# A change to a kernel

A Trainium2 kernel in raw Bass. Each change is traced through the code before it is run; then its result is given, and at the end why.

## The inputs

The reference program's inputs, by name, type and shape:

~~~text
L0_attn_x: float32 [8, 256, 128]
L0_attn_gamma: float32 [128]
L0_attn_beta: float32 [128]
L0_attn_w_qkv: float32 [384, 128]
L0_ffn_wq: float32 [128, 128]
L0_ffn_wk: float32 [32, 128]
L0_ffn_wv: float32 [32, 128]
L0_ffn_wo: float32 [128, 128]
L0_ffn_q_gain: float32 [16]
L0_ffn_k_gain: float32 [4]
L0_ffn_fc_s1: float32 [8, 128, 64]
L0_ffn_fc_s2: float32 [8, 512, 64]
L0_ffn_fc_mix: float32 [8, 512, 128]
L0_ffn_fc_logits: float32 [8]
L0_ffn_pj_s1: float32 [8, 512, 64]
L0_ffn_pj_s2: float32 [8, 128, 64]
L0_ffn_pj_mix: float32 [8, 128, 512]
L0_ffn_pj_logits: float32 [8]
~~~

## The kernel

This version passes the check below. Parts that the changes do not touch are left out, as marked.

~~~python
from contextlib import ExitStack
import concourse.bass as bass
from concourse import mybir
F32 = mybir.dt.float32
BF16 = mybir.dt.bfloat16
U32 = mybir.dt.uint32
ALU = mybir.AluOpType
ACT = mybir.ActivationFunctionType
AX_X = mybir.AxisListType.X
P = 128
BATCH, SEQ, E = 8, 256, 128
HEADS, KV_HEADS, D = 16, 4, 8
GROUPS, QUADS = 4, 4
STRIP = 32
STRIPS = SEQ // STRIP
STREAMS = 4
TURNS = BATCH // STREAMS
TILES = SEQ // P
NHT = TILES * (HEADS + KV_HEADS)
ROWS = 3 * STRIP
MROWS = ROWS + QUADS
HID, BLK, BANK, TOPK = 512, 64, 8, 2
NB_IN = {"fc": E // BLK, "pj": HID // BLK}
SCALE = float(D) ** -0.5
LN_EPS, RMS_EPS = 1e-5, 1e-6
CONSTS = {}
# ... lines 27 to 31 left out
CONST_COLS = _at
def score_units():
    units = []
    for s in (7, 6, 5, 4):
        units += [[(s, 0, 2, 0)], [(s, 2, 2, 0)]]
    units += [[(3, 0, 4, 0)], [(2, 0, 4, 0)], [(1, 0, 4, 0), (0, 0, 4, 256)]]
    return units
def prob_units():
    units = []
    for a, b in ((0, None), (1, 7), (2, 6), (3, 5)):
        for g in (0, 2):
            unit = [(a, g, 2, 0)]
            if b is not None:
                unit.append((b, g, 2, 2 * (SEQ - STRIP * a)))
            units.append(unit)
    units.append([(4, 0, 4, 0)])
    return units
S_UNITS, P_UNITS = score_units(), prob_units()
NS, NP = len(S_UNITS), len(P_UNITS)
S_RING, T_RING, P_RING = 3, 2, 4
BLOCK_TICKS = 14
CORES = 2 * STREAMS
T_START = 3
UNIT_AT = {0: 0, 1: 1, 2: 2, 4: 3, 5: 4, 7: 5, 8: 6, 10: 7, 11: 8}
PRODUCT_AT = {3: 0, 6: 1, 9: 2, 12: 3, 13: 4}
T_TICKS = 14
S_USES = NS + 1
_SPLIT = [(0, "act", "high"), (1, "dve", "resid"), (1, "sp", "rows_high"), (2, "act", "mid"), (3, "sp", "rows_mid"),
          (3, "dve", "low"), (4, "sp", "rows_low"), (7, "dve", "bd_q"), (8, "dve", "bd_k0"),
          (9, "act", "bd_k1_0"), (10, "act", "bd_k1_1"), (11, "act", "bd_k1_2"), (12, "act", "bd_k1_3")]
CHAINS = {
    "front": [(0, "sp", "load"), (2, "dve", "ln_stats"), (2, "pool", "ln_root"), (3, "dve", "ln_out"), (3, "pe", "tr"),
              (4, "dve", "xt"), (4, "pe", "proj"), (5, "pe", "proj_v"), (6, "act", "vbd")]
             + [(5 + t, e, s) for t, e, s in _SPLIT],
    "middle": [(0, "pe", "perm"), (1, "dve", "residual"), (1, "dve", "ln_stats"), (1, "pool", "ln_root"), (2, "dve", "ln_out"),
               (2, "act", "squares"), (3, "dve", "rms_var"), (3, "pool", "rms_root"), (4, "dve", "rms_hat"), (4, "pe", "tr"),
               (5, "act", "xt"), (5, "pe", "proj_tok"), (6, "act", "tok_copy"), (6, "pe", "proj_v"), (7, "act", "vbd"),
               (7, "dve", "head_sums"), (7, "pool", "head_root"), (11, "dve", "head_norm"), (11, "pool", "rope_cos"),
               (12, "dve", "rope_sin"), (12, "pool", "rope_add"), (13, "pe", "tr_qk")]
              + [(14 + t, e, s) for t, e, s in _SPLIT],
    "end": [(0, "pe", "wo"), (1, "dve", "residual"), (1, "act", "squares"), (1, "pool", "sum2"), (2, "dve", "rms_var"),
            (2, "pool", "rms_root"), (3, "dve", "rms_hat"), (3, "pe", "tr"), (4, "act", "xt"), (4, "pe", "fc0"),
            (5, "act", "relu0"), (5, "pool", "square0"), (5, "pe", "fc1"), (6, "act", "relu1"), (6, "pool", "square1"),
            (7, "pe", "pj"), (8, "dve", "last_sum"), (8, "dve", "ln_stats"), (8, "pool", "ln_root"), (9, "dve", "ln_out"),
            (10, "sp", "store")],
    "fold": [(0, "pe", "s1_tr"), (1, "dve", "s1_copy")]
            + [(m + t, e, f"{s}{m}") for m in range(2 * TOPK) for t, e, s in ((1, "pe", "mix"), (2, "act", "copy_a"), (2, "dve", "copy_b"), (3, "sp", "roll"))]
            + [(7, "pe", "fold_fc"), (8, "sp", "negatives"), (9, "pe", "fold_pj"), (10, "dve", "fold_copy"), (10, "pe", "fold_end")],
}
BD_K1 = ("bd_k1_0", "bd_k1_1", "bd_k1_2", "bd_k1_3")
FRONT_STEPS = ("perm", "tr", "proj", "proj_v", "proj_tok", "tr_qk", "wo", "fc0", "fc1", "pj")
class Schedule:
    def __init__(self, chains, maxima, products):
        self.maxima, self.products = maxima, products
        steps = [(start + t, n, i, engine, step, (kind, q)) for n, (start, kind, q) in enumerate(chains)
# ... lines 87 to 89 left out
        self.count, self.use, taken, used = {}, {}, {}, [0, 0]
# ... lines 91 to 97 left out
    def maxima_at(self, tick):
        return [(i, core, tick - start) for i, (start, core) in enumerate(self.maxima) if 0 <= tick - start <= NS + 1]
    def products_at(self, tick):
        return [(i, core, UNIT_AT.get(tick - start), PRODUCT_AT.get(tick - start))
                for i, (start, core) in enumerate(self.products) if 0 <= tick - start < T_TICKS]
    def at(self, tick, engine):
        return [(step, key) for t, _, _, e, step, key in self.steps if t == tick and e == engine]
PROLOGUE = Schedule([(0, "front", 0), (9, "front", 1), (10, "fold", 0)], [(20, CORES)], [])
LOOP = Schedule([(0, "front", 2), (BLOCK_TICKS, "front", 3)]
                + [((q + 1) * BLOCK_TICKS + T_START, "middle", q) for q in range(STREAMS)]
                + [((q + 5) * BLOCK_TICKS + T_START, "end", q) for q in range(STREAMS)]
                + [(5 * BLOCK_TICKS + 11, "front", 0), (6 * BLOCK_TICKS + 10, "front", 1)],
                [(n * BLOCK_TICKS, n + 1) for n in range(CORES)],
                [(n * BLOCK_TICKS + (T_START if n else 0), n) for n in range(CORES)])
def keys_of(s):
    return STRIP * (s + 1)
def queries_of(s):
    return SEQ - STRIP * s
def build(nc, io, out):
    with ExitStack() as ctx:
        def sb(name, shape, dt=F32):
            return ctx.enter_context(nc.sbuf_tensor(name, shape, dt))
        def psum(name, shape, dt=F32):
            return ctx.enter_context(nc.psum_tensor(name, shape, dt))
        def sem(name):
            return ctx.enter_context(nc.semaphore(name))
        front = psum("front", [P, 2, 512])
        score = psum("score", [P, S_RING, 512])
        score_t = psum("score_t", [P, T_RING, 512])
        pv_bank = psum("pv_bank", [P, 512])
        cst = sb("cst", [P, CONST_COLS])
        def const(name):
            return cst[:, CONSTS[name][0]:CONSTS[name][1]]
        setup_ctx = ExitStack()
        def ts(name, shape, dt=F32):
            return setup_ctx.enter_context(nc.sbuf_tensor(name, shape, dt))
# ... lines 134 to 145 left out
        w_fc = sb("w_fc", [P, HID])
        w_pj = sb("w_pj", [P, 4, P])
        minus_half = sb("minus_half", [P, NHT])
        k_bd = [[sb(f"k_bd{q}_{n}", [MROWS, GROUPS * STRIPS, P], BF16) for n in range(2)] for q in range(STREAMS)]
        v_bd = [sb(f"v_bd{q}", [P, STRIPS, GROUPS, STRIP]) for q in range(STREAMS)]
        def per_stream(name, shape, dt=F32):
            return [sb(f"{name}{q}", shape, dt) for q in first_streams]
        def streams():
            return {
                "x_in": per_stream("x_in", [P, TILES, E]), "x_hat": per_stream("x_hat", [P, TILES, E]),
                "x1": per_stream("x1_", [P, TILES, E]), "y1": per_stream("y1_", [P, TILES, E]), "x2": per_stream("x2_", [P, TILES, E]),
                "x_t": per_stream("x_t", [P, SEQ]), "y_t": per_stream("y_t", [P, SEQ]),
                "q_rows": per_stream("q_rows", [MROWS, 2, GROUPS, SEQ], BF16),
                "k_rows": per_stream("k_rows", [ROWS, GROUPS, SEQ], BF16),
                "q_bd": per_stream("q_bd", [ROWS, GROUPS * STRIPS, P], BF16),
                "bn": per_stream("bn", [P, TILES, 6]), "mv": per_stream("mv", [P, TILES, 2]),
                "var_ln": per_stream("var_ln", [P, TILES]), "rstd_ln": per_stream("rstd_ln", [P, TILES]),
                "sumsq": per_stream("sumsq", [P, TILES]), "var_rms": per_stream("var_rms", [P, TILES]),
                "rstd_rms": per_stream("rstd_rms", [P, TILES])}
        first_streams = (0, 1)
        S = streams()
        parts = sb("parts", [P, 3, 2 * SEQ], BF16)
        qk_res = sb("qk_res", [P, 2 * SEQ])
        k_rows_p1 = sb("k_rows_p1", [ROWS, GROUPS, SEQ], BF16)
        gain_in = ts("gain_in", [P, HEADS + KV_HEADS])
        w_raw = ts("w_raw", [P, 5, P])
        wkv_raw = ts("wkv_raw", [2 * KV_HEADS * D, P])
        wo_perm = ts("wo_perm", [P, P])
        logits = ts("logits", [1, 2, BANK])
        top_v = ts("top_v", [1, 2, 8])
# ... lines 176 to 185 left out
        fc_s1_t = [ts(f"fc_s1_t{k}", [BLK, P]) for k in range(TOPK)]
        pj_s1_t = [ts(f"pj_s1_t{k}", [BLK, HID]) for k in range(TOPK)]
        twice = [ts(f"twice{m}", [BLK, 2, 1024]) for m in range(2)]
        rolled = [ts(f"rolled{m}", [BLK, 1024]) for m in range(4)]
        setup_ctx.close()
        first_streams = (2, 3)
        for name, tiles in streams().items():
            S[name] += tiles
        x_in, x_hat, x1, y1, x2, x_t, y_t = (S[n] for n in ("x_in", "x_hat", "x1", "y1", "x2", "x_t", "y_t"))
        q_rows, k_rows, q_bd = (S[n] for n in ("q_rows", "k_rows", "q_bd"))
        bn, mv, var_ln, rstd_ln, sumsq, var_rms, rstd_rms = (S[n] for n in ("bn", "mv", "var_ln", "rstd_ln", "sumsq", "var_rms", "rstd_rms"))
        junk = sb("junk", [P, E])
        qk_tok, qk_sq, qk_n = (sb(n, [P, NHT * D]) for n in ("qk_tok", "qk_sq", "qk_n"))
        qk_c, qk_s = qk_tok, qk_sq
        head_ss, head_var, head_rr, head_rg = (sb(n, [P, NHT]) for n in ("head_ss", "head_var", "head_rr", "head_rg"))
        rot = sb("rot", [P, 2 * SEQ])
        relu = sb("relu", [P, 2 * SEQ])
        hid_t = sb("hid_t", [P, 4, SEQ])
        mx = sb("mx", [P, GROUPS, STRIPS])
        mx_parts = sb("mx_parts", [P, 2, GROUPS * STRIPS], BF16)
        mx_t = sb("mx_t", [2 * GROUPS * STRIPS, P], BF16)
        probs = sb("probs", [P, P_RING, 512])
        rden = sb("rden", [P, SEQ])
        cst_in, wqkv_in, w_in, affine_in, gain_done, logit_in, bank_in = (sem(n) for n in (
            "cst_in", "wqkv_in", "w_in", "affine_in", "gain_in_done", "logit_in", "bank_in"))
        top_done, exp_done, coef_done, coefp_done, coefb_done = (sem(n) for n in ("top_done", "exp_done", "coef_done", "coefp_done", "coefb_done"))
        wqkv_tr, wo_ready, w_tr, w_ready, b16_ready, neg_in = (sem(n) for n in ("wqkv_tr", "wo_ready", "w_tr", "w_ready", "b16_ready", "neg_in"))
        s1_tr, s1_ready, mixed, read_a, read_b, folded, fold_read = (sem(n) for n in ("s1_tr", "s1_ready", "mixed", "read_a", "read_b", "folded", "fold_read"))
# ... lines 214 to 216 left out
        def tsem(name):
            s = sem(name)
            turn_sems.append(s)
            return s
# ... lines 221 to 224 left out
        loaded = [tsem(f"loaded{q}") for q in range(STREAMS)]
        front_full = [tsem("front0_full"), tsem("front1_full")]
        front_read = [tsem("front0_read"), tsem("front1_read")]
        rows_q0, rows_k0, rows_p1, stored = (tsem(n) for n in ("rows_q0", "rows_k0", "rows_p1", "stored"))
        s_done, s_read, m_ready, m_in = (tsem(n) for n in ("s_done", "s_read", "m_ready", "m_in"))
        t_done, p_ready, pv_done, y_ready = (tsem(n) for n in ("t_done", "p_ready", "pv_done", "y_ready"))
        dve_order = tsem("dve_order")
        def flat(tile):
            return tile[:].rearrange("p t e -> p (t e)")
        def source(key):
            return "proj" if key[0] == "front" else "tr_qk"
        members = []
        def sync_setup(sp):
            sp.dma_start(logits[:, 0, :], io["fc_logits"].rearrange("(a b) -> a b", a=1)).then_inc(logit_in, 16)
            sp.dma_start(logits[:, 1, :], io["pj_logits"].rearrange("(a b) -> a b", a=1)).then_inc(logit_in, 16)
            sp.dma_start(cst[:], io["consts"]).then_inc(cst_in, 16)
            for q in range(2):
                sp.dma_start(x_in[q][:], io["x"][q].rearrange("(t p) e -> p t e", p=P)).then_inc(loaded[q], 16)
            sp.dma_start(w_raw[:, 0:3, :], io["w_qkv"].rearrange("(s p) e -> p s e", p=P)).then_inc(wqkv_in, 16)
            sp.dma_start(gamma[:], io["gamma"].rearrange("(a b) -> a b", b=1)).then_inc(affine_in, 16)
            sp.dma_start(beta[:], io["beta"].rearrange("(a b) -> a b", b=1)).then_inc(affine_in, 16)
            sp.dma_start(w_raw[:, 3, :], io["wq"]).then_inc(w_in, 16)
            sp.dma_start(w_raw[:, 4, :], io["wo"]).then_inc(w_in, 16)
# ... lines 248 to 269 left out
        def sync_negatives(sp):
            sp.wait_ge(b16_ready, 1)
            for q in range(STREAMS):
                for n in range(2):
                    src = negsel[ROWS:MROWS, :].rearrange("p (o n) -> p o n", o=1).to_broadcast([QUADS, GROUPS * STRIPS, P])
                    sp.dma_start(k_bd[q][n][ROWS:MROWS, :, :], src).then_inc(neg_in, 16)
        def pool_setup(pool):
            nc.gpsimd.memset(minus_half[:], -0.5).then_inc(pool_set, 1)
            for q in range(STREAMS):
                nc.gpsimd.memset(v_bd[q][:], 0.0).then_inc(pool_set, 1)
            pool.wait_ge(pool_set, 1 + STREAMS)
        def scalar_setup(act):
            act.wait_ge(coef_done, 1)
            nc.scalar.activation(coef_tmp[:, 1, :], coef_tmp[:, 0, :], ACT.Exp).then_inc(exp_done, 1)
            act.wait_ge(pool_set, 1 + STREAMS)
        def vector_setup(dve):
            n_chain = [0]
            def link(ins):
                n_chain[0] += 1
                ins.then_inc(set_chain, 1)
                dve.wait_ge(set_chain, n_chain[0])
# ... lines 291 to 310 left out
            for w, dst in ((0, wq_t), (1, wk_t)):
                nc.vector.tensor_copy(dst[:].rearrange("p (j c g) -> p j g c", j=4, c=D),
                                      tr[:, w, :].rearrange("p (j g c) -> p j g c", j=4, g=4))
            nc.vector.tensor_copy(wv_t[0][:], tr[:, 2, :]).then_inc(w_ready, 1)
            dve.wait_ge(w_in, 64)
            nc.vector.tensor_copy(wo_perm[:].rearrange("p (g j c) -> p j g c", g=4, j=4),
                                  w_raw[:, 4, :].rearrange("p (j g c) -> p j g c", j=4, g=4)).then_inc(wo_ready, 1)
        def vector_fold(dve, step):
            if step == "s1_copy":
                dve.wait_ge(w_tr, 1)
                nc.vector.tensor_copy(wqk_t[:, 0:P], score[:, 0, 0:128])
                nc.vector.tensor_copy(wqk_t[:, P:P + 32], score[:, 0, 128:160])
                for g in range(GROUPS):
                    nc.vector.tensor_copy(wv_t[1][:].rearrange("p (j g c) -> p j g c", j=4, g=4)[:, :, g, :],
                                          score[:, 0, 160:192].rearrange("p (j c) -> p j c", j=4))
                nc.vector.tensor_copy(wo_t[:], score[:, 0, 256:384]).then_inc(w_ready, 1)
                dve.wait_ge(coefp_done, 1)
                nc.vector.tensor_copy(coef_b[:], score[0:BLK, 2, 0:4]).then_inc(coefb_done, 1)
                dve.wait_ge(s1_tr, 1)
                for k in range(TOPK):
                    nc.vector.tensor_copy(fc_s1_t[k][:], pv_bank[0:BLK, k * P:(k + 1) * P])
                    ins = nc.vector.tensor_copy(pj_s1_t[k][:], score_t[0:BLK, k, :])
                ins.then_inc(s1_ready, 1)
                dve.wait_ge(coefb_done, 1)
            elif step == "fold_copy":
                dve.wait_ge(folded, 2)
                nc.vector.tensor_copy(w_fc[:], score[:, 2, :])
                nc.vector.tensor_copy(w_pj[:].rearrange("p t n -> p (t n)"), pv_bank[:]).then_inc(fold_read, 1)
                for name, full in (("cos", cos_t), ("sin", sin_t)):
                    for t in range(TILES):
                        one = const(name)[:, t * D:(t + 1) * D].rearrange("p (o c) -> p o c", o=1)
                        nc.vector.tensor_copy(full[:, t * P:(t + 1) * P].rearrange("p (h c) -> p h c", c=D),
                                              one.to_broadcast([P, HEADS, D]))
                        nc.vector.tensor_copy(full[:, SEQ + t * 32:SEQ + (t + 1) * 32].rearrange("p (h c) -> p h c", c=D),
                                              one.to_broadcast([P, KV_HEADS, D]))
                dve.wait_ge(gain_done, 32)
                for at, h, src in ((0, HEADS, gain_in[:, 0:HEADS]), (TILES * HEADS, KV_HEADS, gain_in[:, HEADS:])):
                    ins = nc.vector.tensor_copy(gain[:, at:at + TILES * h].rearrange("p (t h) -> p t h", t=TILES),
                                                src.rearrange("p (o h) -> p o h", o=1).to_broadcast([P, TILES, h]))
                ins.then_inc(fold_read, 1)
                dve.wait_ge(fold_read, 2)
            else:
                m = int(step[-1])
                dve.wait_ge(mixed, m + 1)
                if m >= 2:
                    dve.wait_ge(roll_in[m - 2], 16)
                for rep in range(2):
                    ins = nc.vector.tensor_scalar(twice_at(m, 1, rep), mixed_at(m, 1), coef_b[:, m:m + 1], None, ALU.mult)
                ins.then_inc(read_b, 1)
        def scalar_fold(act, step):
            m = int(step[-1])
            act.wait_ge(coefb_done, 1)
            act.wait_ge(mixed, m + 1)
            if m >= 2:
                act.wait_ge(roll_in[m - 2], 16)
            for rep in range(2):
                ins = nc.scalar.activation(twice_at(m, 0, rep), mixed_at(m, 0), ACT.Copy, scale=coef_b[:, m:m + 1])
            ins.then_inc(read_a, 1)
        def sync_fold(sp, step):
            if step == "negatives":
                return sync_negatives(sp)
            m = int(step[-1])
            sp.wait_ge(read_a, m + 1)
            sp.wait_ge(read_b, m + 1)
            n_in = NB_IN["fc"] if m < 2 else NB_IN["pj"]
            shift = (members[m] % n_in) * (1024 // n_in)
            both = twice[m % 2][:].rearrange("p a n -> p (a n)")
            sp.dma_start(rolled[m][:], both[:, bass.ds(shift, 1024)]).then_inc(roll_in[m], 16)
        def mix_bank(m, half):
            return (score if m % 2 == 0 else score_t)[0:BLK, half, :]
        def mixed_at(m, half):
            if m < 2:
                return mix_bank(m, half).rearrange("p (g t e) -> p g t e", g=2, t=4)
            return mix_bank(m, half).rearrange("p (g e) -> p g e", g=8)
        def twice_at(m, half, rep):
            if m < 2:
                return twice[m % 2][:, rep, :].rearrange("p (g t h e) -> p g t h e", g=2, t=4, h=2)[:, :, :, half, :]
            return twice[m % 2][:, rep, :].rearrange("p (g h e) -> p g h e", g=8, h=2)[:, :, half, :]
        def tensor_setup(pe):
# ... lines 390 to 392 left out
            for s in range(3):
                mm = pe.transpose(front[:, 0, s * P:(s + 1) * P], w_raw[:, s, :], ident)
            mm.then_inc(wqkv_tr, 1)
            pe.wait_ge(coef_done, 2)
            pe.matmul(score[0:BLK, 2, 0:4], const("ones")[0:1, :], coef[:].rearrange("p a b -> p (a b)"),
# ... lines 398 to 401 left out
            pe.wait_ge(wo_ready, 1)
            pe.transpose(score[:, 0, 256:384], wo_perm[:], ident).then_inc(w_tr, 1)
            pe.wait_ge(w_ready, 1)
        def tensor_fold(pe, step):
# ... lines 406 to 408 left out
            elif step == "s1_tr":
                pe.wait_ge(bank_in, 16 * 12)
                for k in range(TOPK):
                    pe.transpose(pv_bank[0:BLK, k * P:(k + 1) * P], fc_s1_sb[k][:], ident)
                    for t in range(4):
                        mm = pe.transpose(score_t[0:BLK, k, t * P:(t + 1) * P], pj_s1_sb[k][:, t, :], ident)
                mm.then_inc(s1_tr, 1)
            elif step == "fold_fc":
                pe.wait_ge(coefb_done, 1)
                for k in range(TOPK):
                    pe.wait_ge(roll_in[k], 16)
                    for g in range(2):
                        mm = pe.matmul(score[BLK * g:BLK * g + BLK, 2, :], fc_s1_t[k][:, BLK * g:BLK * g + BLK],
                                       rolled[k][:, g * 512:(g + 1) * 512], start=(k == 0), stop=(k == 1), skip_group_check=True)
                mm.then_inc(folded, 1)
            elif step == "fold_pj":
                for k in range(TOPK):
                    pe.wait_ge(roll_in[2 + k], 16)
                    for g in range(8):
                        t, h = divmod(g, 2)
                        mm = pe.matmul(pv_bank[BLK * h:BLK * h + BLK, t * P:(t + 1) * P],
                                       pj_s1_t[k][:, BLK * g:BLK * g + BLK], rolled[2 + k][:, g * P:(g + 1) * P],
                                       start=(k == 0 and t == 0), stop=(k == 1), skip_group_check=True)
                mm.then_inc(folded, 1)
            else:
                m = int(step[-1])
                w, k = divmod(m, TOPK)
                if m == 0:
                    pe.wait_ge(w_ready, 2)
                elif m == 1:
                    pe.wait_ge(s1_ready, 1)
                else:
                    pe.wait_ge(read_a, m - 1)
                    pe.wait_ge(read_b, m - 1)
                for half in range(2):
                    rows = slice(BLK * half, BLK * half + BLK)
                    for g in range(NB_IN["fc"] if w == 0 else NB_IN["pj"]):
                        if w == 0:
                            for t in range(4):
                                mm = pe.matmul(mix_bank(m, half)[:, (g * 4 + t) * BLK:(g * 4 + t + 1) * BLK],
                                               fc_mix_sb[k][rows, t, :].rearrange("p (d g) -> p g d", g=2)[:, g, :],
                                               fc_s2_sb[k][rows, t, :], start=True, stop=True)
                        else:
                            mm = pe.matmul(mix_bank(m, half)[:, g * BLK:(g + 1) * BLK],
                                           pj_mix_sb[k][rows, :].rearrange("p (d g) -> p g d", g=8)[:, g, :],
                                           pj_s2_sb[k][rows, :], start=True, stop=True)
                mm.then_inc(mixed, 1)
        def sync_program(sp, plan, x_rows, o_rows):
            for tick in range(plan.ticks):
                for step, key in plan.at(tick, "sp"):
                    kind, q = key
                    n = plan.count[step, key]
                    if kind == "fold":
                        sync_fold(sp, step)
                    elif step == "load":
                        if plan.products and q < 2:
                            sp.wait_ge(y_ready, STREAMS + q + 1)
                        if plan.products:
                            sp.dma_start(x_in[q][:], x_rows[q]).then_inc(loaded[q], 16)
                    elif step == "store":
                        sp.wait_ge(done["ln_out"], plan.count["ln_out", key])
                        sp.dma_start(o_rows[q], x2[q][:]).then_inc(stored, 16)
                    else:
                        name, moves = {
                            "rows_high": ("high", ((q_rows, 0, 0, 0), (q_rows, 0, 1, 0), (k_rows, 0, 0, 0), (k_rows, 0, 2, 0))),
# ... lines 474 to 487 left out
                for i, core, u in plan.maxima_at(tick):
                    if u == NS + 1:
                        sp.wait_ge(s_read, (i + 1) * S_USES)
                        for j in range(QUADS):
                            sp.dma_start(q_rows[core % STREAMS][ROWS + j:ROWS + j + 1].rearrange("p a g (s n) -> p (a g s) n", n=STRIP),
                                         mx_t[:, STRIP * j:STRIP * j + STRIP]).then_inc(m_in, 16)
            sp.wait_ge(m_in, 64 * len(plan.maxima))
            if plan.products:
                sp.wait_ge(stored, 16 * STREAMS)
        def pool_program(pool, plan):
            for tick in range(plan.ticks):
                for step, key in plan.at(tick, "pool"):
                    kind, q = key
                    if step == "ln_root":
                        pool.wait_ge(done["ln_stats"], plan.count["ln_stats", key])
                        nc.gpsimd.tensor_tensor(rstd_ln[q][:], var_ln[q][:], minus_half[:, 0:TILES], ALU.pow).then_inc(done[step], 1)
                    elif step == "rms_root":
                        pool.wait_ge(done["rms_var"], plan.count["rms_var", key])
                        nc.gpsimd.tensor_tensor(rstd_rms[q][:], var_rms[q][:], minus_half[:, 0:TILES], ALU.pow).then_inc(done[step], 1)
                    elif step == "head_root":
                        pool.wait_ge(done["head_sums"], plan.count["head_sums", key])
                        nc.gpsimd.tensor_tensor(head_rr[:], head_var[:], minus_half[:], ALU.pow).then_inc(done[step], 1)
                    elif step == "rope_cos":
                        pool.wait_ge(done["head_norm"], plan.count["head_norm", key])
                        nc.gpsimd.tensor_tensor(qk_c[:], qk_n[:], cos_t[:], ALU.mult).then_inc(done[step], 1)
                    elif step == "rope_add":
                        pool.wait_ge(done["rope_cos"], plan.count["rope_cos", key])
                        pool.wait_ge(done["rope_sin"], plan.count["rope_sin", key])
                        nc.gpsimd.tensor_tensor(rot[:, SEQ:].rearrange("p (a c g) -> p a g c", c=D, g=4),
                                                qk_c[:, 0:SEQ].rearrange("p (a g c) -> p a g c", g=4, c=D),
                                                qk_s[:, 0:SEQ].rearrange("p (a g c) -> p a g c", g=4, c=D), ALU.add)
                        keys = [t[:, SEQ:].rearrange("p (a o c) -> p a o c", o=1, c=D).to_broadcast([P, 2 * QUADS, GROUPS, D]) for t in (qk_c, qk_s)]
                        nc.gpsimd.tensor_tensor(rot[:, 0:SEQ].rearrange("p (a c g) -> p a g c", c=D, g=4), keys[0], keys[1], ALU.add).then_inc(done[step], 1)
                    elif step == "sum2":
                        bank, n = plan.use["wo", key]
                        pool.wait_ge(front_read[bank], n)
                        nc.gpsimd.tensor_tensor(flat(x1[q]), flat(x2[q]), flat(y1[q]), ALU.add).then_inc(done[step], 1)
                    else:
                        half = int(step[-1])
                        bank, n = plan.use[f"fc{half}", key]
                        pool.wait_ge(front_read[bank], n)
                        nc.gpsimd.tensor_tensor(hid_t[:, 2 * half:2 * half + 2, :].rearrange("p h n -> p (h n)"), relu[:], relu[:], ALU.mult).then_inc(done[step], 1)
        def scalar_program(act, plan):
            for tick in range(plan.ticks):
                for step, key in plan.at(tick, "act"):
# ... lines 533 to 538 left out
                    elif step == "squares":
                        if kind == "middle":
                            src = y1[q]
                            act.wait_ge(done["ln_out"], plan.count["ln_out", key])
                        else:
                            src = x2[q]
                            bank, use = plan.use["wo", key]
                            act.wait_ge(front_read[bank], use)
                        for t in range(TILES):
                            if TILES * (n - 1) + t:
# ... lines 549 to 561 left out
                    elif step == "vbd":
                        bank, use = plan.use["proj_v", key]
                        act.wait_ge(front_full[bank], use)
                        for j in range(QUADS):
                            r = slice(STRIP * j, STRIP * j + STRIP)
                            ins = nc.scalar.activation(v_bd[q][r, :, :, D * j:D * j + D],
                                                       front[r, bank, 0:SEQ].rearrange("p (s g c) -> p s g c", g=4, c=D), ACT.Copy)
                        ins.then_inc(front_read[bank], 1)
                    elif step == "high":
                        bank, use = plan.use[source(key), key]
                        act.wait_ge(front_full[bank], use)
                        if n > 1:
                            act.wait_ge(rows_q0, 48 * (n - 1))
                            act.wait_ge(rows_k0, 48 * (n - 1))
                            act.wait_ge(rows_p1, 96 * (n - 1))
                        nc.scalar.activation(parts[:, 0, :], front[:, bank, :], ACT.Copy).then_inc(done[step], 1)
                    elif step == "mid":
                        bank, use = plan.use[source(key), key]
                        act.wait_ge(front_read[bank], use)
                        nc.scalar.activation(parts[:, 1, :], qk_res[:], ACT.Copy).then_inc(done[step], 1)
                    else:
# ... lines 583 to 585 left out
                        if half:
                            act.wait_ge(done["square0"], n)
                        elif n > 1:
                            act.wait_ge(done["square1"], n - 1)
                        nc.scalar.activation(relu[:], front[:, bank, :], ACT.Relu).then_inc(front_read[bank], 1)
                for i, core, u, _ in plan.products_at(tick):
                    if u is not None:
                        n = i * NP + u
                        act.wait_ge(t_done, n + 1)
                        if n >= P_RING:
                            c, v = divmod(n - P_RING, NP)
                            act.wait_ge(pv_done, c * 5 + v // 2 + 1)
                        nc.scalar.activation(probs[:, n % P_RING, :], score_t[:, n % T_RING, :], ACT.Exp, scale=SCALE).then_inc(p_ready, 1)
                for step, key in plan.at(tick, "act"):
                    if step in BD_K1:
# ... lines 601 to 607 left out
        def vector_program(dve, plan):
            n_order = [0]
            def link(ins):
                n_order[0] += 1
                ins.then_inc(dve_order, 1)
                dve.wait_ge(dve_order, n_order[0])
            def step_of(step, key):
                kind, q = key
                if kind == "fold":
                    vector_fold(dve, step)
                elif step == "ln_stats":
                    if kind == "front":
                        dve.wait_ge(loaded[q], 16)
                        src = x_in[q]
                    else:
                        src = x1[q]
                    for t in range(TILES):
                        ins = nc.vector.bn_stats(bn[q][:, t, :], src[:, t, :])
                    link(ins)
# ... lines 627 to 630 left out
                elif step == "ln_out":
                    src, dst = {"front": (x_in, x_hat), "middle": (x1, y1), "end": (x1, x2)}[kind]
                    dve.wait_ge(done["ln_root"], plan.count["ln_root", key])
                    for t in range(TILES):
                        ins = nc.vector.tensor_scalar(dst[q][:, t, :], src[q][:, t, :], mv[q][:, t, 0:1], rstd_ln[q][:, t:t + 1],
                                                      ALU.subtract, ALU.mult)
                    ins.then_inc(done[step], 1)
                elif step == "rms_var":
                    dve.wait_ge(done["squares"], TILES * plan.count["squares", key])
                    nc.vector.tensor_scalar(var_rms[q][:], sumsq[q][:], 1.0 / E, RMS_EPS, ALU.mult, ALU.add).then_inc(done[step], 1)
                elif step == "rms_hat":
                    dve.wait_ge(done["rms_root"], plan.count["rms_root", key])
                    src = y1[q] if kind == "middle" else x2[q]
                    for t in range(TILES):
                        ins = nc.vector.tensor_scalar(x_hat[q][:, t, :], src[:, t, :], rstd_rms[q][:, t:t + 1], None, ALU.mult)
                    ins.then_inc(done[step], 1)
                elif step == "xt":
                    bank, use = plan.use["tr", key]
                    dve.wait_ge(front_full[bank], use)
                    nc.vector.tensor_scalar(x_t[q][:], front[:, bank, 0:SEQ], gamma[:, 0:1], beta[:, 0:1], ALU.mult, ALU.add).then_inc(front_read[bank], 1)
                elif step == "residual":
                    bank, use = plan.use["perm" if kind == "middle" else "wo", key]
                    a, dst = (x_in, x1) if kind == "middle" else (y1, x2)
                    dve.wait_ge(front_full[bank], use)
                    nc.vector.tensor_tensor(flat(dst[q]), flat(a[q]), front[:, bank, 0:SEQ], ALU.add).then_inc(front_read[bank], 1)
                    dve.wait_ge(front_read[bank], use)
                elif step == "last_sum":
                    bank, use = plan.use["pj", key]
                    dve.wait_ge(front_full[bank], use)
                    dve.wait_ge(done["sum2"], plan.count["sum2", key])
                    nc.vector.tensor_tensor(flat(x1[q]), flat(x1[q]), front[:, bank, 0:SEQ], ALU.add).then_inc(front_read[bank], 1)
                    dve.wait_ge(front_read[bank], use)
                elif step == "head_sums":
                    bank, use = plan.use["proj_tok", key]
                    dve.wait_ge(front_read[bank], use)
                    link(nc.vector.tensor_reduce(head_ss[:], qk_sq[:].rearrange("p (a c) -> p a c", c=D), AX_X, ALU.add))
                    nc.vector.tensor_scalar(head_var[:], head_ss[:], 1.0 / D, RMS_EPS, ALU.mult, ALU.add).then_inc(done[step], 1)
                elif step == "head_norm":
                    dve.wait_ge(done["head_root"], plan.count["head_root", key])
                    link(nc.vector.tensor_tensor(head_rg[:], head_rr[:], gain[:], ALU.mult))
                    nc.vector.tensor_tensor(qk_n[:].rearrange("p (a c) -> p a c", c=D), qk_tok[:].rearrange("p (a c) -> p a c", c=D),
# ... lines 672 to 725 left out
        def tensor_program(pe, plan):
            ident = const("ident")
            def made_by(core):
                if core < 2:
                    return None
                return ("middle" if STREAMS <= core < CORES else "front", core % STREAMS)
# ... lines 732 to 847 left out
            for tick in range(plan.ticks):
                for i, core, u in plan.maxima_at(tick):
                    if u < NS:
                        scores(i, core, u)
                    elif u == NS + 1:
                        pe.wait_ge(m_ready, i + 1)
                        use = i * S_USES + NS
                        pe.wait_ge(s_read, use - S_RING + 1)
                        pe.transpose(score[0:64, use % S_RING, 0:64].bitcast(BF16), mx_parts[:].rearrange("p t n -> p (t n)"), ident_b[:]).then_inc(s_done, 1)
                for _, core, u, pr in plan.products_at(tick):
                    if u is not None:
# ... lines 859 to 866 left out
        def clear_turn():
            with nc.Block() as block:
                @block.gpsimd
                def _(pool):
                    for s in turn_sems:
                        pool.sem_clear(s)
        x_flat = io["x"].rearrange("b n e -> (b n) e")
        o_flat = out.rearrange("b n e -> (b n) e")
        def rows_at(ap, at):
            return ap[bass.ds(at, SEQ)].rearrange("(t p) e -> p t e", p=P)
        with nc.Block() as block:
            @block.sync
            def _(sp):
                sync_setup(sp)
                sync_program(sp, PROLOGUE, None, None)
                sp.wait_ge(neg_in, 16 * 2 * STREAMS)
            @block.gpsimd
            def _(pool):
                pool_setup(pool)
                pool_program(pool, PROLOGUE)
            @block.scalar
            def _(act):
                scalar_setup(act)
                scalar_program(act, PROLOGUE)
            @block.vector
            def _(dve):
                vector_setup(dve)
                vector_program(dve, PROLOGUE)
            @block.tensor
            def _(pe):
                tensor_setup(pe)
                tensor_program(pe, PROLOGUE)
        clear_turn()
        with nc.Fori(0, TURNS) as turn:
            here = turn * (STREAMS * SEQ)
            after = (turn * (STREAMS * SEQ) + STREAMS * SEQ) % (BATCH * SEQ)
            x_rows = [rows_at(x_flat, (after if q < 2 else here) + q * SEQ) for q in range(STREAMS)]
            o_rows = [rows_at(o_flat, here + q * SEQ) for q in range(STREAMS)]
            with nc.Block() as block:
                @block.sync
                def _(sp):
                    sync_program(sp, LOOP, x_rows, o_rows)
                @block.gpsimd
                def _(pool):
                    pool_program(pool, LOOP)
                @block.scalar
                def _(act):
                    scalar_program(act, LOOP)
                @block.vector
                def _(dve):
                    vector_program(dve, LOOP)
                @block.tensor
                def _(pe):
                    tensor_program(pe, LOOP)
            clear_turn()
_INS = {"x": "L0_attn_x", "gamma": "L0_attn_gamma", "beta": "L0_attn_beta", "w_qkv": "L0_attn_w_qkv",
# ... lines 923 to 929 left out
    def part(name):
        return c[:, CONSTS[name][0]:CONSTS[name][1]]
# ... lines 932 to 949 left out
def kernel(**inputs):
# ... lines 951 to 956 left out
    for name, given in _INS.items():
        a = _np.ascontiguousarray(inputs[given])
        arrays[f"in_{name}"] = a
        io[name] = nc.dram_tensor(f"in_{name}", a.shape, _mybir.dt.from_np(a.dtype), kind="ExternalInput").ap()
    arrays["in_consts"] = _constants()
    io["consts"] = nc.dram_tensor("in_consts", (P, CONST_COLS), _mybir.dt.float32, kind="ExternalInput").ap()
    out = nc.dram_tensor("out_x", (BATCH, SEQ, E), _mybir.dt.float32, kind="ExternalOutput").ap()
# ... lines 964 to 967 left out
~~~

## The check

Each version is built for the chip and then run in the instruction-level simulator with its race detector on. The run must end, and the outputs must be finite and agree with the reference within bounds. A version can fail by a data race, a semaphore race, a deadlock, NaN or inf, wrong values, a read of memory that it has not written, or a refusal by the build. The simulator fills memory that was never written with NaN and refuses most reads of bytes that still belong to an earlier tile. The race detector takes semaphore waits and drains, with what follows from them, as order. Queue order serves between TensorE's matmuls and transposes, except in the row-tile case below; on another engine it does not order a compute instruction's write after an earlier compute instruction's read, whatever the distance. It also counts as data races, when nothing orders them, two engines on one PSUM bank and 32-partition quadrant, reads included; two matmuls from different row tiles of one tiling mode into one bank and quadrant; and two Pool instructions in which different Q7 cores both read or both write the same 16 partitions, the cores being counted from each operand's start partition. A wait on an engine's compute instruction covers its earlier compute instructions. Most reads of SBUF or PSUM bytes last written under another tensor's name are refused, padding included.

## Change 1, to the kernel above

~~~diff
--- before.py
+++ after.py
@@ -60,20 +60,21 @@
           (3, "dve", "low"), (4, "sp", "rows_low"), (7, "dve", "bd_q"), (8, "dve", "bd_k0"),
           (9, "act", "bd_k1_0"), (10, "act", "bd_k1_1"), (11, "act", "bd_k1_2"), (12, "act", "bd_k1_3")]
 CHAINS = {
-    "front": [(0, "sp", "load"), (2, "dve", "ln_stats"), (2, "pool", "ln_root"), (3, "dve", "ln_out"), (3, "pe", "tr"),
-              (4, "dve", "xt"), (4, "pe", "proj"), (5, "pe", "proj_v"), (6, "act", "vbd")]
-             + [(5 + t, e, s) for t, e, s in _SPLIT],
+    "load": [(0, "sp", "load")],
+    "front": [(0, "dve", "ln_stats"), (0, "pool", "ln_root"), (1, "dve", "ln_out"), (2, "pe", "tr"),
+              (3, "dve", "xt"), (3, "pe", "proj"), (5, "pe", "proj_v"), (6, "act", "vbd")]
+             + [(4 + t, e, s) for t, e, s in _SPLIT],
     "middle": [(0, "pe", "perm"), (1, "dve", "residual"), (1, "dve", "ln_stats"), (1, "pool", "ln_root"), (2, "dve", "ln_out"),
-               (2, "act", "squares"), (3, "dve", "rms_var"), (3, "pool", "rms_root"), (4, "dve", "rms_hat"), (4, "pe", "tr"),
-               (5, "act", "xt"), (5, "pe", "proj_tok"), (6, "act", "tok_copy"), (6, "pe", "proj_v"), (7, "act", "vbd"),
-               (7, "dve", "head_sums"), (7, "pool", "head_root"), (11, "dve", "head_norm"), (11, "pool", "rope_cos"),
-               (12, "dve", "rope_sin"), (12, "pool", "rope_add"), (13, "pe", "tr_qk")]
-              + [(14 + t, e, s) for t, e, s in _SPLIT],
+               (2, "act", "squares"), (3, "dve", "rms_var"), (3, "pool", "rms_root"), (4, "dve", "rms_hat"), (5, "pe", "tr"),
+               (6, "act", "xt"), (6, "pe", "proj_tok"), (7, "act", "tok_copy"), (7, "pe", "proj_v"), (8, "act", "vbd"),
+               (8, "dve", "head_sums"), (8, "pool", "head_root"), (12, "dve", "head_norm"), (12, "pool", "rope_cos"),
+               (13, "dve", "rope_sin"), (13, "pool", "rope_add"), (14, "pe", "tr_qk")]
+              + [(15 + t, e, s) for t, e, s in _SPLIT],
     "end": [(0, "pe", "wo"), (1, "dve", "residual"), (1, "act", "squares"), (1, "pool", "sum2"), (2, "dve", "rms_var"),
-            (2, "pool", "rms_root"), (3, "dve", "rms_hat"), (3, "pe", "tr"), (4, "act", "xt"), (4, "pe", "fc0"),
-            (5, "act", "relu0"), (5, "pool", "square0"), (5, "pe", "fc1"), (6, "act", "relu1"), (6, "pool", "square1"),
-            (7, "pe", "pj"), (8, "dve", "last_sum"), (8, "dve", "ln_stats"), (8, "pool", "ln_root"), (9, "dve", "ln_out"),
-            (10, "sp", "store")],
+            (2, "pool", "rms_root"), (3, "dve", "rms_hat"), (4, "pe", "tr"), (5, "act", "xt"), (5, "pe", "fc0"),
+            (6, "act", "relu0"), (6, "pool", "square0"), (6, "pe", "fc1"), (7, "act", "relu1"), (7, "pool", "square1"),
+            (8, "pe", "pj"), (9, "dve", "last_sum"), (9, "dve", "ln_stats"), (9, "pool", "ln_root"), (10, "dve", "ln_out"),
+            (11, "sp", "store")],
     "fold": [(0, "pe", "s1_tr"), (1, "dve", "s1_copy")]
             + [(m + t, e, f"{s}{m}") for m in range(2 * TOPK) for t, e, s in ((1, "pe", "mix"), (2, "act", "copy_a"), (2, "dve", "copy_b"), (3, "sp", "roll"))]
             + [(7, "pe", "fold_fc"), (8, "sp", "negatives"), (9, "pe", "fold_pj"), (10, "dve", "fold_copy"), (10, "pe", "fold_end")],
@@ -102,11 +103,12 @@
                 for i, (start, core) in enumerate(self.products) if 0 <= tick - start < T_TICKS]
     def at(self, tick, engine):
         return [(step, key) for t, _, _, e, step, key in self.steps if t == tick and e == engine]
-PROLOGUE = Schedule([(0, "front", 0), (9, "front", 1), (10, "fold", 0)], [(20, CORES)], [])
-LOOP = Schedule([(0, "front", 2), (BLOCK_TICKS, "front", 3)]
+PROLOGUE = Schedule([(2, "front", 0), (11, "front", 1), (10, "fold", 0)], [(15, CORES)], [])
+LOOP = Schedule([(0, "front", 2), (BLOCK_TICKS - 2, "front", 3)]
                 + [((q + 1) * BLOCK_TICKS + T_START, "middle", q) for q in range(STREAMS)]
                 + [((q + 5) * BLOCK_TICKS + T_START, "end", q) for q in range(STREAMS)]
-                + [(5 * BLOCK_TICKS + 11, "front", 0), (6 * BLOCK_TICKS + 10, "front", 1)],
+                + [((q + 5) * BLOCK_TICKS + 5, "load", q) for q in range(STREAMS)]
+                + [(5 * BLOCK_TICKS + 13, "front", 0), (6 * BLOCK_TICKS + 13, "front", 1)],
                 [(n * BLOCK_TICKS, n + 1) for n in range(CORES)],
                 [(n * BLOCK_TICKS + (T_START if n else 0), n) for n in range(CORES)])
 def keys_of(s):
@@ -152,7 +154,7 @@
             return [sb(f"{name}{q}", shape, dt) for q in first_streams]
         def streams():
             return {
-                "x_in": per_stream("x_in", [P, TILES, E]), "x_hat": per_stream("x_hat", [P, TILES, E]),
+                "x_hat": per_stream("x_hat", [P, TILES, E]),
                 "x1": per_stream("x1_", [P, TILES, E]), "y1": per_stream("y1_", [P, TILES, E]), "x2": per_stream("x2_", [P, TILES, E]),
                 "x_t": per_stream("x_t", [P, SEQ]), "y_t": per_stream("y_t", [P, SEQ]),
                 "q_rows": per_stream("q_rows", [MROWS, 2, GROUPS, SEQ], BF16),
@@ -162,10 +164,14 @@
                 "var_ln": per_stream("var_ln", [P, TILES]), "rstd_ln": per_stream("rstd_ln", [P, TILES]),
                 "sumsq": per_stream("sumsq", [P, TILES]), "var_rms": per_stream("var_rms", [P, TILES]),
                 "rstd_rms": per_stream("rstd_rms", [P, TILES])}
+        x_in = [sb(f"x_in{q}", [P, TILES, E]) for q in range(STREAMS)]
         first_streams = (0, 1)
         S = streams()
         parts = sb("parts", [P, 3, 2 * SEQ], BF16)
         qk_res = sb("qk_res", [P, 2 * SEQ])
+        mx = sb("mx", [P, GROUPS, STRIPS])
+        mx_parts = sb("mx_parts", [P, 2, GROUPS * STRIPS], BF16)
+        mx_t = sb("mx_t", [2 * GROUPS * STRIPS, P], BF16)
         k_rows_p1 = sb("k_rows_p1", [ROWS, GROUPS, SEQ], BF16)
         gain_in = ts("gain_in", [P, HEADS + KV_HEADS])
         w_raw = ts("w_raw", [P, 5, P])
@@ -191,7 +197,7 @@
         first_streams = (2, 3)
         for name, tiles in streams().items():
             S[name] += tiles
-        x_in, x_hat, x1, y1, x2, x_t, y_t = (S[n] for n in ("x_in", "x_hat", "x1", "y1", "x2", "x_t", "y_t"))
+        x_hat, x1, y1, x2, x_t, y_t = (S[n] for n in ("x_hat", "x1", "y1", "x2", "x_t", "y_t"))
         q_rows, k_rows, q_bd = (S[n] for n in ("q_rows", "k_rows", "q_bd"))
         bn, mv, var_ln, rstd_ln, sumsq, var_rms, rstd_rms = (S[n] for n in ("bn", "mv", "var_ln", "rstd_ln", "sumsq", "var_rms", "rstd_rms"))
         junk = sb("junk", [P, E])
@@ -201,9 +207,6 @@
         rot = sb("rot", [P, 2 * SEQ])
         relu = sb("relu", [P, 2 * SEQ])
         hid_t = sb("hid_t", [P, 4, SEQ])
-        mx = sb("mx", [P, GROUPS, STRIPS])
-        mx_parts = sb("mx_parts", [P, 2, GROUPS * STRIPS], BF16)
-        mx_t = sb("mx_t", [2 * GROUPS * STRIPS, P], BF16)
         probs = sb("probs", [P, P_RING, 512])
         rden = sb("rden", [P, SEQ])
         cst_in, wqkv_in, w_in, affine_in, gain_done, logit_in, bank_in = (sem(n) for n in (
@@ -238,7 +241,7 @@
             sp.dma_start(logits[:, 0, :], io["fc_logits"].rearrange("(a b) -> a b", a=1)).then_inc(logit_in, 16)
             sp.dma_start(logits[:, 1, :], io["pj_logits"].rearrange("(a b) -> a b", a=1)).then_inc(logit_in, 16)
             sp.dma_start(cst[:], io["consts"]).then_inc(cst_in, 16)
-            for q in range(2):
+            for q in range(STREAMS):
                 sp.dma_start(x_in[q][:], io["x"][q].rearrange("(t p) e -> p t e", p=P)).then_inc(loaded[q], 16)
             sp.dma_start(w_raw[:, 0:3, :], io["w_qkv"].rearrange("(s p) e -> p s e", p=P)).then_inc(wqkv_in, 16)
             sp.dma_start(gamma[:], io["gamma"].rearrange("(a b) -> a b", b=1)).then_inc(affine_in, 16)
@@ -334,7 +337,7 @@
                 dve.wait_ge(coefb_done, 1)
             elif step == "fold_copy":
                 dve.wait_ge(folded, 2)
-                nc.vector.tensor_copy(w_fc[:], score[:, 2, :])
+                nc.vector.tensor_copy(w_fc[:], score_t[:, 0, :])
                 nc.vector.tensor_copy(w_pj[:].rearrange("p t n -> p (t n)"), pv_bank[:]).then_inc(fold_read, 1)
                 for name, full in (("cos", cos_t), ("sin", sin_t)):
                     for t in range(TILES):
@@ -377,7 +380,7 @@
             both = twice[m % 2][:].rearrange("p a n -> p (a n)")
             sp.dma_start(rolled[m][:], both[:, bass.ds(shift, 1024)]).then_inc(roll_in[m], 16)
         def mix_bank(m, half):
-            return (score if m % 2 == 0 else score_t)[0:BLK, half, :]
+            return score_t[0:BLK, half, :]
         def mixed_at(m, half):
             if m < 2:
                 return mix_bank(m, half).rearrange("p (g t e) -> p g t e", g=2, t=4)
@@ -414,11 +417,12 @@
                         mm = pe.transpose(score_t[0:BLK, k, t * P:(t + 1) * P], pj_s1_sb[k][:, t, :], ident)
                 mm.then_inc(s1_tr, 1)
             elif step == "fold_fc":
-                pe.wait_ge(coefb_done, 1)
+                pe.wait_ge(read_a, 2 * TOPK)
+                pe.wait_ge(read_b, 2 * TOPK)
                 for k in range(TOPK):
                     pe.wait_ge(roll_in[k], 16)
                     for g in range(2):
-                        mm = pe.matmul(score[BLK * g:BLK * g + BLK, 2, :], fc_s1_t[k][:, BLK * g:BLK * g + BLK],
+                        mm = pe.matmul(score_t[BLK * g:BLK * g + BLK, 0, :], fc_s1_t[k][:, BLK * g:BLK * g + BLK],
                                        rolled[k][:, g * 512:(g + 1) * 512], start=(k == 0), stop=(k == 1), skip_group_check=True)
                 mm.then_inc(folded, 1)
             elif step == "fold_pj":
@@ -435,11 +439,10 @@
                 w, k = divmod(m, TOPK)
                 if m == 0:
                     pe.wait_ge(w_ready, 2)
-                elif m == 1:
                     pe.wait_ge(s1_ready, 1)
                 else:
-                    pe.wait_ge(read_a, m - 1)
-                    pe.wait_ge(read_b, m - 1)
+                    pe.wait_ge(read_a, m)
+                    pe.wait_ge(read_b, m)
                 for half in range(2):
                     rows = slice(BLK * half, BLK * half + BLK)
                     for g in range(NB_IN["fc"] if w == 0 else NB_IN["pj"]):
@@ -461,10 +464,12 @@
                     if kind == "fold":
                         sync_fold(sp, step)
                     elif step == "load":
-                        if plan.products and q < 2:
+                        if q < 2:
                             sp.wait_ge(y_ready, STREAMS + q + 1)
-                        if plan.products:
-                            sp.dma_start(x_in[q][:], x_rows[q]).then_inc(loaded[q], 16)
+                        else:
+                            bank, use = plan.use["perm", ("middle", q)]
+                            sp.wait_ge(front_read[bank], use)
+                        sp.dma_start(x_in[q][:], x_rows[q]).then_inc(loaded[q], 16)
                     elif step == "store":
                         sp.wait_ge(done["ln_out"], plan.count["ln_out", key])
                         sp.dma_start(o_rows[q], x2[q][:]).then_inc(stored, 16)
@@ -492,6 +497,8 @@
                             sp.dma_start(q_rows[core % STREAMS][ROWS + j:ROWS + j + 1].rearrange("p a g (s n) -> p (a g s) n", n=STRIP),
                                          mx_t[:, STRIP * j:STRIP * j + STRIP]).then_inc(m_in, 16)
             sp.wait_ge(m_in, 64 * len(plan.maxima))
+            for q in range(STREAMS):
+                sp.wait_ge(loaded[q], 16)
             if plan.products:
                 sp.wait_ge(stored, 16 * STREAMS)
         def pool_program(pool, plan):
@@ -617,7 +624,8 @@
                     vector_fold(dve, step)
                 elif step == "ln_stats":
                     if kind == "front":
-                        dve.wait_ge(loaded[q], 16)
+                        if q < 2:
+                            dve.wait_ge(loaded[q], 16)
                         src = x_in[q]
                     else:
                         src = x1[q]
@@ -900,7 +908,7 @@
         with nc.Fori(0, TURNS) as turn:
             here = turn * (STREAMS * SEQ)
             after = (turn * (STREAMS * SEQ) + STREAMS * SEQ) % (BATCH * SEQ)
-            x_rows = [rows_at(x_flat, (after if q < 2 else here) + q * SEQ) for q in range(STREAMS)]
+            x_rows = [rows_at(x_flat, after + q * SEQ) for q in range(STREAMS)]
             o_rows = [rows_at(o_flat, here + q * SEQ) for q in range(STREAMS)]
             with nc.Block() as block:
                 @block.sync
~~~

### Trace

1. Hunks in order.
- CHAINS: `load` becomes its own chain; `front`, `middle` and `end` are retimed.
- Schedules: prologue fronts at 2 and 11, fold at 10, maxima at 15. Loop: front 3 at 12, loads at 75, 89, 103, 117, fronts 0 and 1 at 83 and 97.
- All four `x_in`, and `mx`, `mx_parts`, `mx_t`, are allocated before the `ts` setup tensors.
- `sync_setup` loads four streams onto `loaded[0..3]`.
- `fold_copy` and `fold_fc` use `score_t[:, 0, :]`; `mix_bank` is always `score_t`; the waits on `s1_ready`, `read_a`, `read_b` change.
- The `load` waits change; SP ends with `loaded[q] >= 16`; `ln_stats` waits on `loaded` only for `q < 2`; `x_rows` always uses `after`.

2. Allocation. `x_in[2]`, `x_in[3]` are written during setup and `mx*` during the fold, and they now sit below the released setup region, so they alias nothing. The setup peak grows by 2 × 1024 + 128 + 128 + 256 = 2560 bytes per partition. The loop total is unchanged. The total cannot be formed, since lines 134 to 145 and 176 to 185 are left out.

3. `loaded`. The prologue ends with `sp.wait_ge(loaded[q], 16)` for all four, before `clear_turn`. In turn 0, fronts 2 and 3 read `x_in[2..3]` with no wait, ordered by that end wait and the block boundary. Each turn increments each `loaded[q]` once. Front 0 reads at 83 after the load at 75, front 1 at 97 after 89, both with the wait. `after` is 1024 in turn 0 (batches 4 to 7) and 0 in turn 1, in bounds.

4. Overwriting `x_in`. The last reader is the middle `residual`, at 17 + 14q + 1 = 18, 32, 46, 60. For q = 2, 3 the load waits on `front_read[bank]` at the `perm` use, which `residual` increments. For q = 0, 1 it waits on `y_ready >= 5, 6`, products starting at 59 and 73; `vector_program` prints the increment nowhere, but this wait is unchanged.

5. Fold in `score_t`. Ticks: `s1_tr` 10, `s1_copy` 11, `mix` 11 to 14, copies 12 to 15, rolls 13 to 16, `fold_fc` 17, `fold_pj` 19, `fold_copy` 20. Does `mix0` overwrite the `s1` transposes? It waits `s1_ready >= 1`, raised by the last `tensor_copy` from `score_t[0:BLK, k, :]`. `mix m` waits `read_a, read_b >= m`, the copies of mix m−1 (tick m+1, depending only on `mixed >= m` and `roll_in[m-3]`). ACT reads half 0, DVE half 1: separate banks. `fold_fc` waits for both counts at 4, after the last read of bank 0. Its `start=(k == 0)` groups cover partitions 0–63 and 64–127; the Trainium skill, "PSUM — Partial Sum Buffer", states that groups in different quadrants of a bank are independent. The row tiles of `mix` go to different banks; consecutive mixes are separated by the waits.

6. Maxima now overlap the fold: units at 15 to 25, transpose at 27, all in `score`. Setup writes `score[:, 0]` and `score[0:BLK, 2, 0:4]`, read by DVE in `s1_copy`. PE waits `s1_ready` at tick 11, raised by a later DVE instruction, so those reads are covered before tick 15. After `s1_copy` the fold no longer touches `score`.

7. Maxima inputs. Core 8 is stream 0. Front 0 split starts at 2 + 4 = 6: `rows_low` 10, `bd_q` 13, `bd_k0` 14, before 15. The former 20 was set by the fold's use of `score`.

8. Split timing in the loop. Split starts: front 2 at 4, front 3 at 16, middles at 32, 46, 60, 74, front 0 at 87, front 1 at 101. Each split holds `parts` for offsets 0 to 4; the smallest gap is 12, and the counted waits, `48 * (n - 1)` on `rows_q0` and `rows_k0` and `96 * (n - 1)` on `rows_p1`, keep order. In the prologue the starts are 6 and 15. `k_rows_p1` is read until offset 12: 6 + 12 = 18 against row moves from 15 + 1 = 16. The passing code had starts 5 and 14, the same 9-tick gap. Which move fills `k_rows_p1` and how is left out (474–487, 601–607). In the loop, front 2 reads until 16 while front 3's row moves start at 17.

9. Consumers. Maxima: core n+1 at 14n. Core 2 at 14 needs `bd_q`, `bd_k0` of front 2 at 11, 12. Core 3 at 28 needs 23, 24. Core 4 (middle 0) at 42 needs 39, 40. Core 7 at 84 needs 81, 82. Core 8 at 98 needs 94, 95. Products for core n start at 14n + 3: core 2 at 31 needs `bd_k1` by 16; core 4 at 59 needs 44. All precede.

10. Overwrites of stream buffers. Middle q starts at 14q + 17, the tick after product q ends (14q + 16 for q ≥ 1); its writes from `tr` on moved later. Front 0 `vbd` at 89 and rows at 88 follow core 4's products (59 to 72). Front 1 at 103 follows core 5's (73 to 86). Front 3 moved earlier (12) but follows the previous turn's barrier. End q starts at 73, 87, 101, 115. Front 0 at 83 shares `bn[0]`, `mv[0]`, `x_hat[0]`, `x_t[0]` with end 0: its `ln_stats` at 82, `ln_out` at 83. Front 0 `ln_stats` is also at 83. Does it rewrite `mv[0]` before end 0 `ln_out` reads it? Steps carry the chain index `n`; end chains are listed before these fronts, so end `ln_out` comes first in the tick given a sort by tick and chain (lines 87–89 left out). The passing code had end `ln_out` at 82, front `ln_stats` at 81 + 2 = 83. Now both fall on 83, on one queue: `ln_out` reads `mv[0]`, then `bn_stats` writes `bn`, then `link(ins)` waits on `dve_order`. A wait on an engine's compute instruction covers its earlier compute instructions, so the later `mv` write follows the `ln_out` read. `bn[0]` was read at 82, ordered through `ln_root`, which `ln_out` awaited. Pool's `ln_root` at 83 rewrites `rstd_ln[0]` after `done["ln_stats"]`, a later DVE instruction. End 1: 97, front 1: 97, the same pattern.

11. `front` banks. PE uses by tick around 73–88: wo 73; middle 3 `tr_qk` 73; tr 77, fc0 78, fc1 79, pj 81; front 0 tr 85, proj 86, wo 87, proj_v 88. `proj` is held until `resid` at 88, `wo` until 88, `proj_v` takes a bank at 88: three uses for two banks, with DVE's reads at 88 freeing them and depending on no PE work of tick 88. The move of `proj_v` two ticks behind `proj` fits this. Around 12–20: tr 14, proj 15, proj_v 17, perm 17: `proj` is freed at 17 by `resid`; `proj_v` takes the other bank; `perm` waits for `resid`, which needs only ACT `high` at 16. Bank choice is in `__init__` and `tensor_program`, left out.

12. No printed line shows a fault. The riskiest new access is the same-tick rewrite of `mv[q]` in step 10, closed by `link(ins)`; next, the reuse of `score_t`, closed by `pe.wait_ge(read_a, m)` and `read_b`. Remaining doubt lies in setup space and in the unprinted bank allocation. The forecast is a pass.

Verdict before the run: it passes the check (chance of passing: 62 in 100).

### Result

The version passed the check.

## Why change 1 passed

A near version failed with a data race:

~~~text
RaceCondition: Single-core race (core 0)
WRITE(rolled3) without proper synchronization with prior op WRITE(mx) which is DVE instruction #63, but this WRITE is only synchronized with DVE instructions through #62. The current op is SDMA packets on HWDGE queue of SP (qSPDynamicHW) engines 0,1,2,3,4,5,6,7,8,9,10,11,12,13,14,15 (#47 on engine 0).
Prior Instruction I-438 : DVE TensorReduce wait:S[s_done]>=1 out=[dt.float32@mx_set+7:[[32, 128], [8, 2]]] in=[dt.float32@score_set:[[1536, 128], [256, 2], [1, 256]]] op=AluOpType.max axis=AxisListType.X  update:S[s_read]++1
[cut]
~~~

From that version to this one:

~~~diff
--- before.py
+++ after.py
@@ -170,4 +170,7 @@
         parts = sb("parts", [P, 3, 2 * SEQ], BF16)
         qk_res = sb("qk_res", [P, 2 * SEQ])
+        mx = sb("mx", [P, GROUPS, STRIPS])
+        mx_parts = sb("mx_parts", [P, 2, GROUPS * STRIPS], BF16)
+        mx_t = sb("mx_t", [2 * GROUPS * STRIPS, P], BF16)
         k_rows_p1 = sb("k_rows_p1", [ROWS, GROUPS, SEQ], BF16)
         gain_in = ts("gain_in", [P, HEADS + KV_HEADS])
@@ -205,7 +208,4 @@
         relu = sb("relu", [P, 2 * SEQ])
         hid_t = sb("hid_t", [P, 4, SEQ])
-        mx = sb("mx", [P, GROUPS, STRIPS])
-        mx_parts = sb("mx_parts", [P, 2, GROUPS * STRIPS], BF16)
-        mx_t = sb("mx_t", [2 * GROUPS * STRIPS, P], BF16)
         probs = sb("probs", [P, P_RING, 512])
         rden = sb("rden", [P, SEQ])
~~~

The exposed spot is SBUF reuse after `setup_ctx.close()`. The change moves the prologue maxima from tick 20 to `[(15, CORES)]`, so DVE writes `mx` while the fold's `ts` tensors are live. `roll3` runs at tick 16, and `fold_pj` reads `rolled[3]` at 19.

In the near version `mx` was still allocated after the close, and the message shows it sharing bytes with `rolled3`. I-438 is the first unit's max (`s_done>=1`, strip 7), DVE #63. The DMA into `rolled[3]` waits only on `read_a` and `read_b` reaching 4. That covers DVE through #62, likely the last `tensor_scalar` of `copy_b3`.

The rule comes from the message: two writes to the same bytes, one by a compute engine and one by a DMA, need waits or drains, or what follows from them, to order them, whatever the tensors are named. The Trainium skill, "Trainium Architecture — The Big Picture", also calls unsynced concurrent access to one memory a real hazard.

The original kernel allocated `mx` after the close too. There the maxima began at 20, after `fold_pj` had run `pe.wait_ge(roll_in[2 + k], 16)`, so `s_done` covered both the DMA and the reads.

This version allocates `mx`, `mx_parts` and `mx_t` before `rolled` and before the close, so `rolled` gets other bytes and they own theirs. Moving only `mx` is not run.

On a chip. No chip run of this version is shown, and a pass in the simulator leaves that open.

The trace in hindsight. Step 2 decided it: `mx*` "alias nothing". Step 12 ranked another access first.

False steps:
- Step 2, "`mx*` during the fold": the message shows this for `mx` only. The transpose of `mx_parts` is at tick 27, so `mx_t` is likely written after the fold ends at 20; its writer is left out.
- Step 5, "depending only on": `copy_a` also waits `coefb_done >= 1`.
- Step 9, "start at 14n + 3": core 0 starts at 0.
- Step 12, "riskiest new access": the original already had end 1 `ln_out` and front 1 `ln_stats` both at 96.

Step 7's reason for tick 20 was a guess; that tick also put the first write of `mx` after the last use of `rolled[3]`. Steps 4, 8, 10 and 11 rested on left-out lines: `y_ready`, `k_rows_p1`, the sort and the `mv` write, `resid` and bank choice. The pass settles setup space for the build, and bank allocation for the simulator.

To carry over. When a schedule change moves a step earlier into the setup phase, list the tensors it writes that were allocated after the setup region was released. Check that each either gets its own bytes or is written after a wait covering the last setup access there.
